# A change to a kernel

A Trainium2 kernel in raw Bass. Each change is traced through the code before it is run; then its result is given, and at the end why.

## The inputs

From the reference program:

~~~python
kernel_name = 'mk_prb_d2_jaxref_r8_f9c1cd'
~~~

The reference program's inputs, by name, type and shape:

~~~text
L0_attn_x: float32 [32, 256, 128]
L0_attn_Wq: float32 [128, 128]
L0_attn_bq: float32 [128]
L0_attn_Wdown: float32 [128, 32]
L0_attn_bdown: float32 [32]
L0_attn_Wup: float32 [32, 256]
L0_attn_bup: float32 [256]
L0_attn_Wout: float32 [128, 128]
L0_attn_bout: float32 [128]
L0_ffn_W_gate: float32 [128, 8]
L0_ffn_W_in: float32 [8, 128, 512]
L0_ffn_b_in: float32 [8, 512]
L0_ffn_W_out: float32 [8, 512, 128]
L0_ffn_b_out: float32 [8, 128]
L1_attn_W_in: float32 [128, 384]
L1_attn_b_in: float32 [384]
L1_attn_k0: float32 [1, 128, 128]
L1_attn_k1: float32 [1, 128, 128]
L1_attn_gamma: float32 [128]
L1_attn_beta: float32 [128]
L1_attn_W_out: float32 [128, 128]
L1_attn_b_out: float32 [128]
L1_ffn_gate_w: float32 [8, 128]
L1_ffn_w1: float32 [8, 128, 512]
L1_ffn_b1: float32 [8, 512]
L1_ffn_w2: float32 [8, 512, 128]
L1_ffn_b2: float32 [8, 128]
~~~

## The kernel

This version passes the check below. Parts that the changes do not touch are left out, as marked.

~~~python
import concourse.bass as bass
from concourse import mybir
from contextlib import ExitStack
P = 128
BATCH, TIME, D = 32, 256, 128
BLKS = TIME // P
NT = BATCH * BLKS
H, DH = 16, 8
LAT = 32
E, HID = 8, 512
MK = HID // P
FT = 256
FR = FT // P
NF = 2 * NT * P // FT + E - 1
# ... lines 15 to 19 left out
TAPS = 128
SCALE = float(DH) ** -0.5
EPS = 1e-5
BIG = 3.0e38
C_ID, C_TRI, C_R8, C_THR, C_IOTA = 0, P, 2 * P, 2 * P + E, 2 * P + E + NT * P // FT
# ... lines 25 to 27 left out
R_END = 1024
B_QKV, B_O0, B_IN1, B_O1, B_END = 0, 3 * D, 4 * D, 7 * D, 8 * D
WCAT = HID + MK * D + MK
NPAIR = NT // 2
NG = NT // 4
OWN = 11
T_FIRST = 10
QKV_APART = T_FIRST + 2
def tiles_of(b):
    f0, f1 = (7 * (b - T_FIRST + i) // 2 for i in range(2))
    return [f for f in range(max(f0, 0), min(f1, NF))]
FIRST = ((0, 16), (16, 32), (32, NT))
LAST_STEP = max(NPAIR + 2, T_FIRST + 2 * NF // 7)
def mixed_layers(nc, x, consts, w128, w32, rows, moe0, bout0, moe1, bout1, kpad0, kpad1, out):
# ... lines 42 to 45 left out
    with ctx:
        def sb(name, shape, dt=fp32):
            return ctx.enter_context(nc.sbuf_tensor(name, shape, dt))
        def sem(name):
            return ctx.enter_context(nc.semaphore(name))
        def dram(name, shape, dt=fp32):
            return nc.dram_tensor(name, shape, dt, kind="Internal").ap()
        sorted_x = [dram(f"sorted_x{n}", (NFILL * FILL * P, DR)) for n in range(2)]
# ... lines 54 to 59 stand in the diff
        BG = sb("BG", [P, 16384])
        FF = sb("FF", [P, 8736])
        TPB = sb("TPB", [P, 3072 + FILL * DR])
        cst = sb("cst", [P, C_END])
        w1s = sb("w1s", [P, W_END])
        w3s = sb("w3s", [LAT, LAT + 2 * D + P - LAT + 1])
        ones = sb("ones", [P, P])
        bdn = sb("bdn", [LAT, P])
# ... lines 68 to 74 stand in the diff
        stats = sb("stats", [P, NT, 6])
        mean = sb("mean", [P, NT])
        rstd = sb("rstd", [P, NT])
        rhn = sb("rhn", [P, NT])
        rawv = sb("rawv", [P, NT])
        shift = sb("shift", [P, NT])
        var = sb("var", [P, NT])
        sdev = sb("sdev", [P, NT])
        tmp = sb("tmp", [P, NT])
        wt = sb("wt", [P, 2, NT])
        small = sb("small", [P, 6, E])
        best = sb("best", [P, 6, NT])
        idx = sb("idx", [P, 2, NT], u32)
        eid = sb("eid", [P, NFL], i32)
        yidx = sb("yidx", [P, 4, FR], u32)
        tags = sb("tags", [P, 2, NT], u32)
        ident = cst[:, C_ID:C_ID + P]
        tri = cst[:, C_TRI:C_TRI + P]
        rank8 = cst[:, C_R8:C_R8 + E]
        thr = cst[:, C_THR:C_THR + NTHR]
        iota = cst[:, C_IOTA:C_IOTA + NFL]
        prod = BG[:, 0:8192].rearrange("p (s n) -> p s n", s=2)
        prodv = BG[:, 8192:12288]
        xp = BG[:, 12288:13312].rearrange("p (s n) -> p s n", s=4)
        S = BG[:, 13312:14336].rearrange("p (s n) -> p s n", s=2)
        Mx = BG[:, 14336:14368]
        Sm = BG[:, 14368:14400]
        Rc = BG[:, 14400:14432]
        O = BG[:, 14432:14688]
        On = BG[:, 14688:15456].rearrange("p (s n) -> p s n", s=3)
# ... lines 105 to 114 stand in the diff
        X2 = X[:, :, :].rearrange("p j d -> p (j d)")
        Vj = V.rearrange("p (d j) -> p j d", j=NT)
        VX1j = BG[:, :].rearrange("p (d j) -> p j d", j=NT)
        X2j = X2.rearrange("p (d j) -> p j d", j=NT)
        Yr = [Y0, Y0]
# ... lines 120 to 125 left out
        rt = [FF[:, i * 512:(i + 1) * 512].rearrange("p (j e) -> p j e", e=E) for i in range(9)]
        rcmp = FF[:, 5120:5120 + NFL * E]
        rws = TPB[0:1, 0:R_END]
# ... lines 129 to 132 left out
        ps = [ctx.enter_context(nc.psum_tensor(f"ps{i}", [P, 512], fp32)) for i in range(8)]
        psH = ps[0:4]
        psT, psY, psQ, psA = ps[4:8]
        psC = [psQ, psA]
        psS = [psH[2], psH[3]]
        psP = psA
        s_x = [sem(f"x_loaded{i}") for i in range(4)]
        s_cst = sem("weights_loaded")
        s_w3 = sem("kv_weights_loaded")
        s_set = sem("setup_done")
# ... lines 143 to 148 stand in the diff
        s_v = sem("vector_step")
        s_bf = sem("bout_loaded")
        s_bo3st = sem("bout_parts_stored")
        s_var = sem("variance_ready")
        s_rstd = sem("std_ready")
# ... lines 154 to 191 left out
        s_resst = sem("x1_stored")
        s_resld = sem("x1_loaded")
# ... lines 194 to 199 left out
        s_cmm = sem("conv_psum")
        s_cev = sem("conv_ready")
        s_cg = sem("conv_gathered")
# ... lines 203 to 213 left out
        moe, bout_d, kpad = [moe0, moe1], [bout0, bout1], [kpad0, kpad1]
        YW = 8 * 2 * D
        def qkv_bank(m, t):
            return (psT, psY)[t] if m < QKV_APART else psQ
        def wait(eng, s, n):
            if n > 0:
                eng.wait_ge(s, n)
        def qk_product(eng, b, t, h0=0, n=H):
# ... lines 222 to 224 left out
            return eng.tensor_tensor(
                prod[:, b % 2, o:o + n * D].rearrange("p (h g e) -> p h g e", h=n, g=H),
                q[:, :, None, :].to_broadcast([P, n, H, DH]), k[:, None, :, :].to_broadcast([P, n, H, DH]), ALU.mult)
        @block.sync
        def _(sp):
            for c in range(4):
                k, b0 = c // 2, (c % 2) * 16
                sp.dma_start(X[:, c * 16:(c + 1) * 16, :], x_v[:, k, b0:b0 + 16, :]).then_inc(s_x[c], 16)
            xt_pairs = xt_d.rearrange("g p (h n) -> g h p n", h=2)
            def fill(layer, c):
                sp.dma_start(fill_v[layer][c, :, :], pat).then_inc(s_zf[layer], 16)
            def load_xp(m):
                wait(sp, s_qps, 2 * (m - 4) + 2)
                sp.dma_start(xp[:, m % 4, :], xt_pairs[m // 2, m % 2, :, :]).then_inc(s_xp[m % 4], 16)
            sp.wait_ge(s_pat, 1)
            for c in range(NFILL - NG):
                fill(0, c)
            for g in range(NG):
                sp.wait_ge(s_xt, g + 1)
                sp.dma_start(xt_d[g, :, :], xT0[:, g % 8, :]).then_inc(s_xtst[g % 8], 16)
                fill(0, NFILL - NG + g)
                if g == 1:
                    for s in range(2):
                        sp.wait_ge(s_xtst[s], 16)
                    for m in range(4):
                        load_xp(m)
            for s in range(8):
                sp.wait_ge(s_xtst[s], 16 * (NG // 8))
            def load_rows(layer, f):
                G = layer * NF + f
                sp.dma_start(xs[:, G % 4, :, :].rearrange("p r n -> p (r n)"), sx_v[layer][f, :, :])\
                    .then_inc(s_xs[G % 4], 16)
            def load_weights(layer, f):
                G = layer * NF + f
                e = sp.value_load(eid[0:1, f:f + 1], min_val=0, max_val=E - 1)
                sp.dma_start(wc[:, G % 4, :], moe[layer][ds(e, 1), :, :].rearrange("a p n -> p (a n)"))\
                    .then_inc(s_w[G % 4], 16)
                sp.dma_start(bo[0:3, G % 4, :], bo3_d[layer][:, ds(e * D, D)]).then_inc(s_w[G % 4], 16)
            def first_tiles(layer):
                sp.wait_ge(s_route, layer + 1)
                for f in range(4):
                    load_weights(layer, f)
                sp.wait_ge(s_sc, 16 * 2 * NT * (layer + 1))
                for f in range(4):
                    load_rows(layer, f)
            def tile_ahead(layer, f):
                sp.wait_ge(s_yev, layer * NF + f - 3)
                load_rows(layer, f)
                load_weights(layer, f)
            def load_outputs(layer):
                for s in range(4):
                    last = max(G for G in range((layer + 1) * NF) if G % 4 == s)
                    sp.wait_ge(s_ysc[s], 32 * (last // 4 + 1))
                for i in range(8):
                    if layer == 0 and i == 0:
                        sp.wait_ge(s_sub, NPAIR)
                    if layer == 1 and i == 0:
                        sp.wait_ge(s_cg, NG)
                    wait(sp, s_comb, 8 * layer + i - 3 if i >= 4 else 0)
                    sp.dma_start(Yr[layer][:, i % 4, :, :].rearrange("p c n -> p (c n)"),
                                 y_v[layer][:, i * YW:(i + 1) * YW]).then_inc(s_yl[i % 4], 16)
            sp.wait_ge(s_bo3st, 32)
            for m in range(4, T_FIRST + 4):
# ... lines 288 to 291 left out
            for b in range(T_FIRST, LAST_STEP + 1):
                if b + 4 < NPAIR:
# ... lines 294 to 298 left out
            for i in range(8):
                sp.wait_ge(s_comb, i + 1)
                sp.dma_start(res_d[:, i * 1024:(i + 1) * 1024], X2[:, i * 1024:(i + 1) * 1024]).then_inc(s_resst, 16)
            def conv_matrices(cv):
                for n in range(D // 8):
                    N = 16 * cv + n
                    wait(sp, s_cmm, N - 2)
                    if N == 2:
                        sp.wait_ge(s_pps, NT)
                    src = bass.AP(kpad[cv].tensor, n * (8 * 3 * TAPS) + cv, [[1, P], [3 * TAPS, 8], [1, 2 * P]])
                    sp.dma_start(tp[N % 3], src).then_inc(s_tp[N % 3], 16)
            sp.wait_ge(s_zf[1], 16 * NFILL)
# ... lines 311 to 322 stand in the diff
                sp.wait_ge(s_oev, 2 * i + 2)
                sp.wait_ge(s_comb, 8 + i + 1)
                k, b0 = i // 4, (i % 4) * 8
                sp.dma_start(out_v[:, k, b0:b0 + 8, :], R[:, 8 * i:8 * i + 8, :]).then_inc(s_out, 16)
            sp.wait_ge(s_out, 16 * 8)
            for n in range(2):
                sp.wait_ge(s_zf[n], 16 * NFILL)
        @block.gpsimd
        def _(pool):
            psteps = [0]
            def plink(ins):
                psteps[0] += 1
                ins.then_inc(s_pst, 1)
                pool.wait_ge(s_pst, psteps[0])
            plink(pool.memset(pat, 0.0))
# ... lines 338 to 352 stand in the diff
                for k in range(2):
                    wait(pool, s_sc, 16 * NT * (2 * layer + k))
                    pool.tensor_copy(XN[:, :, D + 1], wt[:, k, :])
                    plink(pool.tensor_copy(XN[:, :, D].bitcast(u32), tags[:, k, :]))
                    for j in range(NT):
# ... lines 358 to 368 left out
            for b in range(OWN - 1, LAST_STEP + 1):
                late = [f - 3 for f in tiles_of(b) if f >= 3]
                if b + 1 < NPAIR:
# ... lines 372 to 378 left out
                scatter_outputs(0, f)
            scatter(1)
            for f in range(NF):
                scatter_outputs(1, f)
        @block.scalar
# ... lines 384 to 393 stand in the diff
                if layer == 0:
                    wait(act, s_gate, G - 7)
                    wait(act, s_xtst[g % 8], 16 * (g // 8))
                    act.copy(xT0[:, g % 8, :], psH[g % 2][:, :]).then_inc(s_xt, 1)
                else:
                    wait(act, s_gate, G - 1)
                    act.copy(xT[:, g % 2, :], psH[g % 2][:, :]).then_inc(s_xt, 1)
            def std_dev(n, src, j0, j1):
                act.wait_ge(s_var, n)
                act.activation(sdev[:, j0:j1], src[:, j0:j1], ACT.Sqrt).then_inc(s_rstd, 1)
            def rows_T(layer, f):
                G = layer * NF + f
                act.wait_ge(s_XT, G + 1)
                wait(act, s_H, 2 * (G - 2) + 2)
                act.copy(xsT[:, G % 2, :], psT[:, 0:FT]).then_inc(s_xsT, 1)
            def gelus(layer, f):
                G = layer * NF + f
                wait(act, s_Y, G - 1)
                for m in range(MK):
                    if m % 2 == 0:
                        act.wait_ge(s_H, 2 * G + 1 + m // 2)
                    g = act.activation(hT[:, G % 2, m, :], psH[2 * (G % 2) + m // 2][:, (m % 2) * FT:(m % 2 + 1) * FT],
                                       ACT.Gelu, bias=wc[:, G % 4, HID + MK * D + m:HID + MK * D + m + 1])
                g.then_inc(s_gelu, 1)
            def expert_evac(layer, f):
                G = layer * NF + f
                act.wait_ge(s_Y, G + 1)
                wait(act, s_ysc[G % 4], 32 * (G // 4))
                act.copy(yidx[:, G % 4, :], xs[:, G % 4, :, D].bitcast(u32))
                for r in range(FR):
                    t = act.activation(ys[:, G % 4, r * D:(r + 1) * D], psY[:, r * D:(r + 1) * D], ACT.Copy,
                                       scale=xs[:, G % 4, r, D + 1:D + 2])
                t.then_inc(s_yev, 1)
            def evac_qkv(m, t):
                bank = qkv_bank(m, t)
                act.wait_ge(s_qps, 2 * m + t + 1)
                if t == 0:
                    wait(act, s_pv, m - 3)
                if m < OWN:
                    if t == 0:
                        wait(act, s_own, m - 1)
                    for dst, c in ((psH[m % 2][:, t * D:(t + 1) * D], 0), (qkv[:, m % 4, t, D:2 * D], D)):
                        act.copy(dst.rearrange("p (e h) -> p e h", e=DH),
                                 bank[:, c:c + D].rearrange("p (h e) -> p e h", e=DH))
                    act.copy(qkv[:, m % 4, t, 2 * D:3 * D], bank[:, 2 * D:3 * D]).then_inc(s_qkv, 1)
                else:
                    act.copy(qkv[:, m % 4, t, :], bank[:, 0:3 * D]).then_inc(s_qkv, 1)
            def pair_heads(b):
                act.wait_ge(s_ot, b + 1)
                wait(act, s_ao, b)
                act.copy(OT, psQ[:, 0:256]).then_inc(s_otsb, 1)
            def pair_exp(b):
# ... lines 446 to 462 stand in the diff
                    evac_qkv(m, t)
            act.wait_ge(s_rin, 1)
            act.activation(best[:, 4, :], best[:, 4, :], ACT.Exp).then_inc(s_ex, 1)
            for b in range(LAST_STEP + 1):
                tiles = tiles_of(b)
                if b == T_FIRST:
                    rows_T(0, 0)
                    rows_T(0, 1)
                for c in range(max(len(tiles), 3)):
                    if c < len(tiles):
                        gelus(0, tiles[c])
                    if c == 0 and 3 <= b < NPAIR + 3:
# ... lines 475 to 488 stand in the diff
                std_dev(4 + q, var, 16 * q, 16 * q + 16)
                if q > 0:
# ... lines 491 to 502 stand in the diff
                s = g % 2
                act.wait_ge(s_htr, g + 1)
                wait(act, s_pps, 4 * (g - 2) + 4)
                if g < 2:
                    act.wait_ge(s_gate, 2 * NG)
                aff = dict(scale=w1s[:, W_GAM:W_GAM + 1], bias=w1s[:, W_BET:W_BET + 1])
                act.activation(xT[:, s, :], psH[s][:, :], ACT.Identity, **aff)
                act.activation(xTr[:, s, :].rearrange("p (k n) -> p k n", k=4),
                               psH[s][:, :].rearrange("p (k n) -> p k n", k=4)[:, :, ::-1],
                               ACT.Identity, **aff).then_inc(s_hT, 1)
            affine(0)
            for g in range(NG):
                if g + 1 < NG:
                    affine(g + 1)
                if g == 0:
# ... lines 518 to 520 left out
                    act.wait_ge(s_resst, 16 * 8)
                for j in range(4 * g, 4 * g + 4):
                    act.wait_ge(s_pps, j + 1)
                    act.copy(VX1j[:, j, :], psH[2 + j % 2][:, 0:2 * D])
                    act.copy(X2j[:, j, :], psH[2 + j % 2][:, 2 * D:3 * D]).then_inc(s_pev, 1)
# ... lines 526 to 534 left out
            def out_T(g):
                act.wait_ge(s_ctr, g + 1)
                wait(act, s_ops, g - 1)
                act.copy(xT[:, g % 2, :], psH[g % 2][:, :]).then_inc(s_cT, 1)
            for g in range(NG):
                out_T(g)
        @block.tensor
        def _(pe):
            pe.wait_ge(s_cst, 48)
            pe.wait_ge(s_w3, 16)
            pe.wait_ge(s_set, 1)
            def key_value(row):
                kv = row.rearrange("p (g e) -> p g e", g=H)
                return ((0, kv[:, :, 0:DH]), (D, kv[:, :, DH:2 * DH].rearrange("p g e -> p e g")))
            for c0, w in key_value(w3s[:, P:P + 2 * D]):
# ... lines 550 to 573 stand in the diff
                    pe.wait_ge(s_qkv, 2 * NPAIR)
                def gates(g):
                    pe.wait_ge(s_xt, NG * layer + g + 1)
                    for k in range(4):
                        j = 4 * g + k
                        bank, c0 = (psQ, j * E) if j < 48 else (psA, (j - 48) * E)
                        n = min(P, 512 - c0)
                        src = xT0[:, g % 8, :] if layer == 0 else xT[:, g % 2, :]
                        t = pe.matmul(bank[:, c0:c0 + n], src[:, k * P:(k + 1) * P],
                                      w1s[:, wg:wg + n], start=True, stop=True)
                    t.then_inc(s_gate, 1)
                for g in range(NG):
                    pe.wait_ge(s_xn, NG * layer + g + 1)
                    wait(pe, s_xt, NG * layer + g - 1)
                    for k in range(4):
                        t = pe.transpose(psH[g % 2][:, k * P:(k + 1) * P], XN[:, 4 * g + k, 0:D], ident)
# ... lines 590 to 592 left out
                gates(NG - 1)
            def route_counts(layer):
                pe.wait_ge(s_rank, layer + 1)
                pe.matmul(psA[:, 0:E], tri, small[:, 0, :], start=True, stop=True)
                pe.matmul(psA[:, E:2 * E], ones[:, :], small[:, 0, :], start=True, stop=True).then_inc(s_tot, 1)
            def rows_X(layer, f):
                G = layer * NF + f
                pe.wait_ge(s_xs[G % 4], 16 * (G // 4 + 1))
                wait(pe, s_xsT, G)
# ... lines 602 to 604 left out
            def hidden(layer, f):
# ... lines 606 to 608 left out
                wait(pe, s_gelu, G - 1)
                if G < 2:
                    pe.wait_ge((s_own, s_sub)[G], OWN)
                for m in range(MK):
                    t = pe.matmul(psH[2 * (G % 2) + m // 2][:, (m % 2) * FT:(m % 2 + 1) * FT],
# ... lines 614 to 616 left out
            def expert_out(layer, f):
                G = layer * NF + f
                pe.wait_ge(s_gelu, G + 1)
                wait(pe, s_yev, G)
                pe.matmul(psY[:, 0:FT].rearrange("p (r d) -> p r d", r=FR), ones3[:, :],
                          bo[:, G % 4, None, :].to_broadcast([P, FR, D]), start=True, stop=False)
                for r in range(FR):
                    for m in range(MK):
                        t = pe.matmul(psY[:, r * P:(r + 1) * P], hT[:, G % 2, m, r * P:(r + 1) * P],
# ... lines 626 to 628 left out
            def heads_T(b):
                pe.wait_ge(s_on, b + 1)
                pe.wait_ge(s_qkv, 2 * min(b + 5, NPAIR))
                wait(pe, s_xup, b)
                for t in range(2):
                    i = pe.transpose(psQ[:, t * P:(t + 1) * P], On[:, b % 3, t * P:(t + 1) * P], ident)
# ... lines 635 to 641 stand in the diff
                                  w1s[:, W_O0:W_O0 + D], start=False, stop=(t == 1))
                i.then_inc(s_ao, 1)
            def sum_products(b):
                pe.wait_ge(s_own, b + 1)
                wait(pe, s_sub, b - 1)
# ... lines 647 to 651 left out
            def qkv_tile(m, t):
                bank = qkv_bank(m, t)
                if t == 0:
                    pe.wait_ge(s_xp[m % 4], 16 * (m // 4 + 1))
                if m < QKV_APART:
                    wait(pe, s_qkv, 2 * m - 1 + t)
                else:
# ... lines 659 to 670 stand in the diff
            route_counts(0)
            sum_products(0)
            pe.wait_ge(s_route, 1)
            for b in range(LAST_STEP + 1):
                tiles = tiles_of(b)
                if b == T_FIRST:
                    pe.wait_ge(s_qkv, 2 * QKV_APART)
                    rows_X(0, 0)
                for c in range(max(len(tiles), 3)):
                    if c == 1 and 3 <= b < NPAIR + 3:
# ... lines 681 to 687 left out
                    if c == 0 and 3 <= b < NPAIR + 3:
                        heads_T(b - 3)
                    if c == 2 and b + 2 < NPAIR:
# ... lines 691 to 695 left out
                    if c == 2 and b + 2 < NPAIR:
                        qkv_tile(b + 2, 1)
            transposes_and_gates(1, W_G1)
            def hn_T(g):
                pe.wait_ge(s_hg, g + 1)
                wait(pe, s_hT, g - 1)
                for k in range(4):
                    t = pe.transpose(psH[g % 2][:, k * P:(k + 1) * P], xg[:, g % 2, k * P:(k + 1) * P], ident)
                t.then_inc(s_htr, 1)
            def project(g):
                pe.wait_ge(s_hT, g + 1)
# ... lines 707 to 713 stand in the diff
                    t.then_inc(s_pps, 1)
            hn_T(0)
            for g in range(NG):
                if g == 3:
                    route_counts(1)
                if g + 1 < NG:
# ... lines 720 to 722 left out
            def convolution(cv):
                diag = P if cv == 0 else 0
                for n in range(D // 8):
                    N = 16 * cv + n
                    pe.wait_ge(s_tp[N % 3], 16 * (N // 3 + 1))
                    wait(pe, s_cev, N - 1)
                    for k in range(8):
                        col, bank = 512 * n + 64 * k, psC[n % 2]
                        n0, n1 = (2 * NT, NT + NT // 2) if k < 7 else (NT, NT // 2)
                        c0 = k * NT + NT // 2
                        pe.matmul(bank[:, k * NT:k * NT + n0], tp[N % 3][:, k, diag:diag + P], V[:, col:col + n0],
                                  start=True, stop=False)
                        t = pe.matmul(bank[:, c0:c0 + n1], tp[N % 3][:, k, P - diag:2 * P - diag], V[:, col:col + n1],
# ... lines 736 to 739 left out
            pe.wait_ge(s_cev, 16)
# ... lines 741 to 749 left out
            def out_tiles_T(g):
                pe.wait_ge(s_cg, g + 1)
                wait(pe, s_cT, g - 1)
                for k in range(4):
                    t = pe.transpose(psH[g % 2][:, k * P:(k + 1) * P], X[:, 4 * g + k, :], ident)
                t.then_inc(s_ctr, 1)
            def out_project(g):
# ... lines 757 to 763 stand in the diff
                                  w1s[:, W_O1:W_O1 + D], start=False, stop=(k == 3))
                t.then_inc(s_ops, 1)
            out_tiles_T(0)
            for g in range(NG):
                if g + 1 < NG:
# ... lines 769 to 771 left out
        def _(dve):
# ... lines 773 to 777 left out
            def link(ins):
                dve.wait_ge(s_v, mark(ins))
            def stats_of(src, j0, j1, loads=False):
                for j in range(j0, j1):
                    if loads and j % 16 == 0:
                        dve.wait_ge(s_x[j // 16], 16)
                    t = dve.bn_stats(stats[:, j, :], src[:, j, :])
                link(t)
            def variance(j0, j1):
                me, qe, mo, qo = (stats[:, j0:j1, i] for i in (1, 2, 4, 5))
                mn, rv, vr, tm = (a[:, j0:j1] for a in (mean, rawv, var, tmp))
                dve.tensor_tensor(mn, me, mo, ALU.add)
                link(dve.tensor_tensor(tm, me, mo, ALU.subtract))
                dve.tensor_tensor(rv, qe, qo, ALU.add)
                link(dve.tensor_tensor(tm, tm, tm, ALU.mult))
                dve.tensor_scalar(mn, mn, 0.5, None, ALU.mult)
                link(dve.tensor_scalar(tm, tm, 0.25, None, ALU.mult))
                link(dve.scalar_tensor_tensor(out=rv, in0=rv, scalar=1.0 / D, in1=tm, op0=ALU.mult, op1=ALU.add))
                dve.tensor_scalar(vr, rv, 1.0, EPS, ALU.mult, ALU.add).then_inc(s_var, 1)
            def inverse_root(dst, src, n, j0, j1):
                ds_, sr, tm, sd = (a[:, j0:j1] for a in (dst, src, tmp, sdev))
                dve.wait_ge(s_var, n)
# ... lines 800 to 802 left out
            def newton(r, v, t):
                link(dve.tensor_tensor(t, r, r, ALU.mult))
                link(dve.tensor_tensor(t, t, v, ALU.mult))
                link(dve.tensor_scalar(t, t, -0.5, 1.5, ALU.mult, ALU.add))
                link(dve.tensor_tensor(r, r, t, ALU.mult))
            def normalise(j0, j1):
                for j in range(j0, j1):
                    t = dve.tensor_scalar(XN[:, j, 0:D], X[:, j, :], mean[:, j:j + 1], rstd[:, j:j + 1],
                                          ALU.subtract, ALU.mult)
                    if j % 4 == 3:
                        t.then_inc(s_xn, 1)
            rt_L, oh1, oh2, t0, _, Mk, C, rt_X = rt[0:8]
# ... lines 815 to 818 left out
            def be(ap):
                return ap[:, None, :].to_broadcast([P, NT, E])
            def route_scores(layer):
                dve.wait_ge(s_gate, NG * (layer + 1))
                dst = rt_L if layer == 0 else rt_X
                dve.tensor_copy(dst[:, 0:48, :], psQ[:, 0:48 * E].rearrange("p (j e) -> p j e", e=E))
                link(dve.tensor_copy(dst[:, 48:NT, :], psA[:, 0:16 * E].rearrange("p (j e) -> p j e", e=E)))
                if layer == 1:
                    link(dve.tensor_reduce(m1, rt_X, AX.X, ALU.max))
                    link(dve.tensor_tensor(rt_X, rt_X, bt(m1, E), ALU.subtract))
                    dve.sem_inc(s_rin, 1)
            def route_softmax():
                dve.wait_ge(s_ex, 2)
                link(dve.tensor_reduce(m1, rt_X, AX.X, ALU.add))
                link(dve.reciprocal(m2, m1))
                link(dve.tensor_tensor(rt_L, rt_X, bt(m2, E), ALU.mult))
            def route_best(n):
                m, k, oh = ((m1, k1, oh1), (m2, k2, oh2))[n]
                link(dve.tensor_reduce(m, rt_L, AX.X, ALU.max))
                link(dve.tensor_tensor(t0, rt_L, bt(m, E), ALU.is_equal))
                link(dve.tensor_tensor(t0, t0, be(rank8), ALU.mult))
                link(dve.tensor_reduce(k, t0, AX.X, ALU.max))
                link(dve.tensor_tensor(oh, be(rank8), bt(k, E), ALU.is_equal))
                if n == 0:
                    link(dve.scalar_tensor_tensor(out=rt_L, in0=oh, scalar=-BIG, in1=rt_L, op0=ALU.mult, op1=ALU.add))
            def route_weights(layer):
                if layer == 0:
                    dve.wait_ge(s_ex, 1)
                    link(dve.tensor_scalar(tb, ta, 1.0, None, ALU.add))
                    link(dve.reciprocal(wt[:, 0, :], tb))
                    link(dve.tensor_tensor(wt[:, 1, :], ta, wt[:, 0, :], ALU.mult))
                else:
                    link(dve.tensor_tensor(ta, m1, m2, ALU.add))
                    link(dve.tensor_scalar(ta, ta, 1e-9, None, ALU.add))
# ... lines 853 to 855 left out
            def route_ranks(layer):
                if layer == 0:
                    link(dve.tensor_tensor(ta, m2, m1, ALU.subtract))
                    dve.sem_inc(s_rin, 1)
                link(dve.tensor_tensor(Mk, oh1, oh2, ALU.add))
                for e in range(E):
                    sc = dve.tensor_tensor_scan(C[:, :, e], ones[:, 0:NT], Mk[:, :, e], 0.0, ALU.mult, ALU.add)
                link(sc)
                dve.tensor_copy(small[:, 0, :], C[:, NT - 1, :]).then_inc(s_rank, 1)
            def route_offsets(layer):
                dve.wait_ge(s_tot, layer + 1)
                link(dve.tensor_copy(small[:, 1:3, :].rearrange("p a e -> p (a e)"), psA[:, 0:2 * E]))
                cmp = rcmp[:, 0:E * NTHR].rearrange("p (e q) -> p e q", e=E)
                link(dve.tensor_tensor(cmp, tot[:, :, None].to_broadcast([P, E, NTHR]),
                                       thr[:, None, :].to_broadcast([P, E, NTHR]), ALU.is_gt))
                link(dve.tensor_reduce(nt, cmp, AX.X, ALU.add))
                link(dve.tensor_tensor_scan(end, ones[:, 0:E], nt, 0.0, ALU.mult, ALU.add))
                link(dve.tensor_tensor(off, end, nt, ALU.subtract))
                link(dve.tensor_scalar(off, off, float(FT), -1.0, ALU.mult, ALU.add))
                link(dve.tensor_tensor(off, off, base, ALU.add))
                link(dve.tensor_tensor(C, C, be(off), ALU.add))
            def route_rows():
                for k, oh in ((0, oh1), (1, oh2)):
                    link(dve.tensor_tensor(t0, C, oh, ALU.mult))
                    link(dve.tensor_reduce(ta, t0, AX.X, ALU.add))
                    link(dve.tensor_copy(idx[:, k, :], ta))
                dve.sem_inc(s_rows, 1)
                ecmp = rcmp[:, 0:NFL * E].rearrange("p (f e) -> p f e", e=E)
                link(dve.tensor_tensor(ecmp, iota[:, :, None].to_broadcast([P, NFL, E]),
                                       end[:, None, :].to_broadcast([P, NFL, E]), ALU.is_ge))
                ef = rt_L.rearrange("p j e -> p (j e)")[:, 0:NFL]
                link(dve.tensor_reduce(ef, ecmp, AX.X, ALU.add))
                dve.tensor_scalar(eid[:, :], ef, float(E - 1), None, ALU.min).then_inc(s_route, 1)
            def own_product(b):
                dve.wait_ge(s_qkv, 2 * b + 2)
                n = DH // 2
                for t in range(2):
                    for e0 in (0, n):
                        q = psH[b % 2][:, t * D + e0 * H:t * D + (e0 + n) * H].rearrange("p (e h) -> p e h", e=n)
                        k = qkv[:, b % 4, t, D + e0 * H:D + (e0 + n) * H].rearrange("p (e g) -> p e g", e=n)
                        o = t * 2048 + e0 * H * H
                        i = dve.tensor_tensor(
                            prod[:, b % 2, o:o + n * H * H].rearrange("p (e h g) -> p e h g", e=n, h=H),
                            q[:, :, :, None].to_broadcast([P, n, H, H]), k[:, :, None, :].to_broadcast([P, n, H, H]),
                            ALU.mult)
                i.then_inc(s_own, 1)
            def scores(b):
# ... lines 903 to 906 left out
                else:
                    dve.wait_ge(s_pp, 2 * (b - OWN) + 2)
                    link(dve.tensor_reduce(S[:, b % 2, :], prod[:, b % 2, :].rearrange("p (n d) -> p n d", d=DH),
                                           AX.X, ALU.add))
                    raw = S3
                wait(dve, s_sub, b)
                link(dve.tensor_reduce(Mx, raw, AX.X, ALU.max))
                dve.tensor_tensor(S3, raw, Mx[:, :, None].to_broadcast([P, 2 * H, H]), ALU.subtract).then_inc(s_sub, 1)
            def add_heads(b):
                dve.wait_ge(s_ao, b + 1)
                xv = X[:, 2 * b:2 * b + 2, :].rearrange("p a d -> p (a d)")
                dve.tensor_tensor(xv, xv, psQ[:, 0:256], ALU.add).then_inc(s_xup, 1)
            def weighted(b):
                dve.wait_ge(s_exp, b + 1)
                summed = mark(dve.tensor_reduce(Sm, psP[:, :].rearrange("p (n g) -> p n g", g=H), AX.X, ALU.add))
                for t in range(2):
                    v = qkv[:, b % 4, t, 2 * D:3 * D].rearrange("p (e g) -> p e g", e=DH)
                    for h0 in (0, H // 2):
                        n, o, so = H // 2, t * 2048 + h0 * D, t * 256 + h0 * H
                        i = dve.tensor_tensor(
# ... lines 927 to 929 left out
                            v[:, None, :, :].to_broadcast([P, n, DH, H]), ALU.mult)
# ... lines 931 to 936 left out
                reduced = mark(dve.tensor_reduce(O, prodv.rearrange("p (n g) -> p n g", g=H), AX.X, ALU.add))
                dve.wait_ge(s_v, max(inverted, reduced))
                wait(dve, s_ot, b - 2)
                dve.tensor_tensor(On[:, b % 3, :].rearrange("p (n e) -> p n e", e=DH), O.rearrange("p (n e) -> p n e", e=DH),
                                  Rc[:, :, None].to_broadcast([P, 2 * H, DH]), ALU.mult).then_inc(s_on, 1)
            def combine(layer, dst, i):
                dve.wait_ge(s_yl[i % 4], 16 * (2 * layer + i // 4 + 1))
                y = Yr[layer][:, i % 4, :, :]
                dv = dst[:, 8 * i:8 * i + 8, :]
                link(dve.tensor_tensor(dv, dv, y[:, :, D:2 * D], ALU.add))
                dve.tensor_tensor(dv, dv, y[:, :, 0:D], ALU.add).then_inc(s_comb, 1)
# ... lines 948 to 961 stand in the diff
                stats_of(X, *FIRST[n], loads=True)
                variance(*FIRST[n])
            def first_rows(n):
                newton(*inverse_root(rstd, var, n + 1, *FIRST[n]))
                normalise(*FIRST[n])
# ... lines 967 to 972 stand in the diff
            dve.tensor_copy(wqkv[:, D:3 * D], psT[:, 0:2 * D]).then_inc(s_set, 1)
            first_stats(2)
            first_rows(2)
            route_scores(0)
            route_best(0)
# ... lines 978 to 982 left out
            for s in range(8):
                dve.wait_ge(s_xtst[s], 16 * (NG // 8))
            own_product(0)
            dve.wait_ge(s_bo3st, 32)
            for b in range(NPAIR + 1):
                if b + 1 < OWN:
                    own_product(b + 1)
                if b < NPAIR:
# ... lines 991 to 993 left out
            for b in range(NPAIR - 2, NPAIR):
                add_heads(b)
            dve.wait_ge(s_xup, NPAIR)
            for q in range(4):
                for i in (2 * q, 2 * q + 1):
                    combine(0, X, i)
                c = slice(16 * q, 16 * q + 16)
# ... lines 1001 to 1012 stand in the diff
                for k in range(4):
                    j = 4 * g + k
                    t = dve.tensor_scalar(xg[:, g % 2, k * D:(k + 1) * D], XN[:, j, 0:D], rhn[:, j:j + 1], None, ALU.mult)
                t.then_inc(s_hg, 1)
            routing = {1: lambda: (route_scores(1), route_softmax()), 2: lambda: route_best(0),
                       3: lambda: route_best(1), 4: lambda: (route_ranks(1), route_weights(1)),
                       5: lambda: route_offsets(1), 6: route_rows}
            for g in range(NG):
# ... lines 1021 to 1023 left out
            def conv_gate(cv, n, gate):
                dve.wait_ge(s_cmm, 16 * cv + n + 1)
                sl = slice(512 * n, 512 * n + 512)
                dve.tensor_tensor(V[:, sl], psC[n % 2][:, :], gate[:, sl], ALU.mult).then_inc(s_cev, 1)
            dve.wait_ge(s_pev, NT)
            for n in range(D // 8):
# ... lines 1030 to 1042 stand in the diff
                dve.tensor_tensor(rv, rv, psH[2 + g % 2][:, :], ALU.add).then_inc(s_oev, 1)
            for i in range(8):
                block_out(2 * i)
                block_out(2 * i + 1)
                dve.wait_ge(s_oev, 2 * i + 2)
                combine(1, R, i)
def kernel(**inputs):
# ... lines 1050 to 1054 left out
    consts = _np.concatenate([
        _np.eye(P), _np.triu(_np.ones((P, P)), 1), _np.tile(_np.arange(E, 0, -1), (P, 1)),
        _np.tile(FT * _np.arange(NTHR), (P, 1)), _np.tile(_np.arange(NFL), (P, 1)),
        -1.0 * (_np.arange(P)[:, None] >= [[1, 2]])], 1).astype(_np.float32)
    def experts(w_in, b_in, w_out):
        return _np.concatenate([w_in, w_out.reshape(E, MK, P, D).transpose(0, 2, 1, 3).reshape(E, P, MK * D),
                                b_in.reshape(E, MK, P).transpose(0, 2, 1)], 2)
    def padded(k):
        return _np.pad(k, ((0, 0), (TAPS, TAPS)))
    arrays = {
# ... lines 1065 to 1070 left out
        "rows": _np.concatenate([a["L0_attn_bq"], a["L0_attn_bup"], a["L0_attn_bout"], a["L1_attn_b_in"],
# ... lines 1072 to 1086 left out
~~~

## The check

Each version is built for the chip and then run in the instruction-level simulator with its race detector on. The run must end, and the outputs must be finite and agree with the reference within bounds. A version can fail by a data race, a semaphore race, a deadlock, NaN or inf, wrong values, a read of memory that it has not written, or a refusal by the build. The simulator fills memory that was never written with NaN and refuses most reads of bytes that still belong to an earlier tile. The race detector takes semaphore waits and drains, with what follows from them, as order. Queue order serves between TensorE's matmuls and transposes, except in the row-tile case below; on another engine it does not order a compute instruction's write after an earlier compute instruction's read, whatever the distance. It also counts as data races, when nothing orders them, two engines on one PSUM bank and 32-partition quadrant, reads included; two matmuls from different row tiles of one tiling mode into one bank and quadrant; and two Pool instructions in which different Q7 cores both read or both write the same 16 partitions, the cores being counted from each operand's start partition. A wait on an engine's compute instruction covers its earlier compute instructions. Most reads of SBUF or PSUM bytes last written under another tensor's name are refused, padding included.

## Change 1, to the kernel above

~~~diff
--- before.py
+++ after.py
@@ -54,6 +54,7 @@
         y_d = [dram(f"y_tok{n}", (2 * TOKS + FILL * P, D)) for n in range(2)]
         xt_d = dram("xt_d", (NG, P, 4 * P))
         bo3_d = [dram(f"bo3_{n}", (3, E * D), bf16) for n in range(2)]
+        b3_d = dram("b3_d", (3, B_END), bf16)
         res_d = dram("res_d", (P, NT * D))
         X = sb("X", [P, NT, D])
         XN = sb("XN", [P, NT, DR])
@@ -68,7 +69,6 @@
         wqkv = sb("wqkv", [P, 3 * D])
         b3 = sb("b3", [P, B_END], bf16)
         ones3 = sb("ones3", [P, P], bf16)
-        ones96 = sb("ones96", [P, P], bf16)
         bo = sb("bo", [P, 4, P], bf16)
         xg = sb("xg", [P, 2, 4 * P])
         xT = sb("xT", [P, 2, 4 * P])
@@ -105,10 +105,12 @@
         OT = BG[:, 15456:15712]
         Y0 = BG[:, 0:8192].rearrange("p (s c n) -> p s c n", s=4, c=8)
         xT0 = BG[:, 0:4096].rearrange("p (s n) -> p s n", s=8)
-        boutf = BG[0:E, 8192:8448]
-        rest = BG[0:E, 8448:8704]
-        bout3 = BG[0:E, 8704:9088].bitcast(bf16).rearrange("p (i n) -> p i n", i=3)
-        minus = BG[:, 9088:9152].bitcast(bf16)
+        biasf = BG[0:E, 8192:8576]
+        biasr = BG[0:E, 8576:8960]
+        bias3 = BG[0:E, 8960:9536].bitcast(bf16).rearrange("p (i n) -> p i n", i=3)
+        kvf = BG[0:1, 9536:9792]
+        kvr = BG[0:1, 9792:10048]
+        kv3 = BG[0:1, 10048:10432].bitcast(bf16).rearrange("p (i n) -> p i n", i=3)
         V = BG[:, 0:8192]
         X1 = BG[:, 8192:16384]
         R = X1.rearrange("p (j d) -> p j d", d=D)
@@ -143,6 +145,9 @@
         s_wps = sem("fused_weights_psum")
         s_bps = sem("bias_psum")
         s_b3 = sem("bias_parts_ready")
+        s_b3set = sem("bias_parts_cleared")
+        s_b3st = sem("bias_parts_stored")
+        s_kv = sem("key_value_bias_ready")
         s_pst = sem("pool_part_step")
         s_pat = sem("fill_pattern_ready")
         s_zf = [sem(f"sorted_x{n}_filled") for n in range(2)]
@@ -311,12 +316,13 @@
             conv_matrices(0)
             sp.wait_ge(s_route, 2)
             conv_matrices(1)
-            sp.wait_ge(s_cev, 16)
-            sp.wait_ge(s_resst, 16 * 8)
-            for i in range(8):
-                sp.dma_start(X1[:, i * 1024:(i + 1) * 1024], res_d[:, i * 1024:(i + 1) * 1024]).then_inc(s_resld, 16)
             first_tiles(1)
             for f in range(4, NF):
+                if f == 8:
+                    sp.wait_ge(s_resst, 16 * 8)
+                if 8 <= f < 16:
+                    i = f - 8
+                    sp.dma_start(X1[:, i * 1024:(i + 1) * 1024], res_d[:, i * 1024:(i + 1) * 1024]).then_inc(s_resld, 16)
                 tile_ahead(1, f)
             load_outputs(1)
             for i in range(8):
@@ -338,15 +344,26 @@
             pool.iota(patr[:, :, D].bitcast(u32), [[1, FILL]], base=2 * TOKS, channel_multiplier=FILL).then_inc(s_pat, 1)
             for k in range(2):
                 pool.iota(tags[:, k, :], [[2, NT]], base=k, channel_multiplier=2 * NT)
-            pool.wait_ge(s_bf, 32)
-            plink(pool.tensor_copy(bout3[:, 0, :], boutf))
-            plink(pool.tensor_tensor(rest, boutf, bout3[:, 0, :], ALU.subtract))
-            plink(pool.tensor_copy(bout3[:, 1, :], rest))
-            plink(pool.tensor_tensor(rest, rest, bout3[:, 1, :], ALU.subtract))
-            plink(pool.tensor_copy(bout3[:, 2, :], rest))
+            def split(dst, src, left):
+                plink(pool.tensor_copy(dst[:, 0, :], src))
+                plink(pool.tensor_tensor(left, src, dst[:, 0, :], ALU.subtract))
+                plink(pool.tensor_copy(dst[:, 1, :], left))
+                plink(pool.tensor_tensor(left, left, dst[:, 1, :], ALU.subtract))
+                plink(pool.tensor_copy(dst[:, 2, :], left))
+            pool.wait_ge(s_bf, 48)
+            split(bias3, biasf, biasr)
+            rows_d = b3_d.rearrange("i (r d) -> r i d", d=D)
+            for r0, r1 in ((0, 1), (3, E)):
+                pool.dma_start(rows_d[r0:r1, :, :], bias3[r0:r1, :, 0:D]).then_inc(s_b3st, 16)
+            pool.wait_ge(s_kv, 1)
+            split(kv3, kvf, kvr)
+            pool.dma_start(b3_d[:, D:3 * D].rearrange("(a i) n -> a i n", a=1), kv3).then_inc(s_b3st, 16)
             for layer in range(2):
-                pool.dma_start(bo3_d[layer].rearrange("i (e d) -> e i d", e=E), bout3[:, :, layer * D:(layer + 1) * D])\
+                pool.dma_start(bo3_d[layer].rearrange("i (e d) -> e i d", e=E), bias3[:, :, (1 + layer) * D:(2 + layer) * D])\
                     .then_inc(s_bo3st, 16)
+            pool.wait_ge(s_b3set, 1)
+            pool.wait_ge(s_b3st, 48)
+            pool.dma_start(b3[0:3, :], b3_d).then_inc(s_b3, 16)
             def scatter(layer):
                 pool.wait_ge(s_rows, layer + 1)
                 pool.wait_ge(s_zf[layer], 16 * NFILL)
@@ -384,10 +401,11 @@
         def _(act):
             act.dma_start(w3s[:, :], w32).then_inc(s_w3, 16)
             act.dma_start(rws, rows).then_inc(s_cst, 16)
+            act.dma_start(biasf[:, 0:D], rows.rearrange("a (r d) -> (a r) d", d=D)).then_inc(s_bf, 16)
             act.dma_start(cst[:, :], consts).then_inc(s_cst, 16)
             act.dma_start(w1s[:, :], w128).then_inc(s_cst, 16)
             for layer in range(2):
-                act.dma_start(boutf[:, layer * D:(layer + 1) * D], bout_d[layer]).then_inc(s_bf, 16)
+                act.dma_start(biasf[:, (1 + layer) * D:(2 + layer) * D], bout_d[layer]).then_inc(s_bf, 16)
             def copy_xT(layer, g):
                 G = layer * NG + g
                 act.wait_ge(s_tr, G + 1)
@@ -446,17 +464,12 @@
                 act.wait_ge(s_sub, b + 1)
                 wait(act, s_pv, b)
                 act.activation(psP[:, :], S[:, b % 2, :], ACT.Exp, scale=SCALE).then_inc(s_exp, 1)
-            def bias_part(i):
-                act.wait_ge(s_bps, i + 1)
-                r = slice(32 * i, 32 * i + 1)
-                act.copy(b3[r, 0:384], psY[r, 0:384])
-                act.copy(b3[r, 384:896], psH[2][r, :])
-                act.copy(b3[r, 896:1024], psH[3][r, 0:128]).then_inc(s_b3, 1)
-            for i in range(3):
-                bias_part(i)
-            for n, (j0, j1) in enumerate(FIRST):
-                std_dev(n + 1, var, j0, j1)
-            for g in range(NG):
+            std_dev(1, var, *FIRST[0])
+            std_dev(2, var, *FIRST[1])
+            for g in range(4):
+                copy_xT(0, g)
+            std_dev(3, var, *FIRST[2])
+            for g in range(4, NG):
                 copy_xT(0, g)
             for m in range(2):
                 for t in range(2):
@@ -475,14 +488,14 @@
                         pair_heads(b - 3)
                     if c == 2 and b + 2 < NPAIR:
                         evac_qkv(b + 2, 0)
+                    if c == (1 if b < T_FIRST else 2) and b < NPAIR:
+                        pair_exp(b)
                     if c < len(tiles) and tiles[c] > 0:
                         expert_evac(0, tiles[c] - 1)
                     if c < len(tiles) and tiles[c] + 2 < NF:
                         rows_T(0, tiles[c] + 2)
                     if c < len(tiles) and tiles[c] == NF - 1:
                         expert_evac(0, NF - 1)
-                    if c == 1 and b < NPAIR:
-                        pair_exp(b)
                     if c == 2 and b + 2 < NPAIR:
                         evac_qkv(b + 2, 1)
             for q in range(4):
@@ -491,12 +504,13 @@
                     for g in range(4 * q - 4, 4 * q):
                         copy_xT(1, g)
                 act.wait_ge(s_shift, q + 1)
+                if q == 3:
+                    std_dev(8, tmp, 0, NT)
                 for j in range(16 * q, 16 * q + 16):
                     t = act.activation(XN[:, j, 0:D], X[:, j, :], ACT.Identity, scale=rstd[:, j:j + 1],
                                        bias=shift[:, j:j + 1])
                     if j % 4 == 3:
                         t.then_inc(s_xn, 1)
-            std_dev(8, tmp, 0, NT)
             for g in range(12, 16):
                 copy_xT(1, g)
             def affine(g):
@@ -550,24 +564,10 @@
                 t = pe.matmul(psT[:, c0:c0 + D], w3s[:, 0:P], w, start=True, stop=True)
             t.then_inc(s_wps, 1)
             one = ones[0:1, :]
-            def bias_rows(i):
-                wait(pe, s_b3, i)
-                def less(out, c0, n):
-                    return pe.matmul(out, minus, b3[:, c0:c0 + n], start=False, stop=True)
-                def row(out, c0, n):
-                    t = pe.matmul(out, one, rws[:, c0:c0 + n], start=True, stop=(i == 0))
-                    return t if i == 0 else less(out, c0, n)
-                row(psY[:, 0:D], 0, D)
-                for (c0, w), (_, r) in zip(key_value(w3s[:, P:P + 2 * D]), key_value(rws[:, D:3 * D])):
-                    out = psY[:, D + c0:2 * D + c0]
-                    pe.matmul(out, one, r, start=True, stop=False)
-                    pe.matmul(out, bdn[:, :], w, start=False, stop=(i == 0))
-                    if i > 0:
-                        less(out, D + c0, D)
-                row(psH[2][:, :], 3 * D, 4 * D)
-                row(psH[3][:, 0:D], 7 * D, D).then_inc(s_bps, 1)
-            for i in range(3):
-                bias_rows(i)
+            for (c0, w), (_, r) in zip(key_value(w3s[:, P:P + 2 * D]), key_value(rws[:, D:3 * D])):
+                pe.matmul(psY[:, c0:c0 + D], one, r, start=True, stop=False)
+                t = pe.matmul(psY[:, c0:c0 + D], bdn[:, :], w, start=False, stop=True)
+            t.then_inc(s_bps, 1)
             def transposes_and_gates(layer, wg):
                 if layer == 1:
                     pe.wait_ge(s_xup, NPAIR)
@@ -635,7 +635,7 @@
                 i.then_inc(s_ot, 1)
             def heads_out(b):
                 pe.wait_ge(s_otsb, b + 1)
-                pe.matmul(psQ[:, 0:256].rearrange("p (t d) -> p t d", t=2), ones96[:, :],
+                pe.matmul(psQ[:, 0:256].rearrange("p (t d) -> p t d", t=2), ones3[:, :],
                           b3[:, None, B_O0:B_O0 + D].to_broadcast([P, 2, D]), start=True, stop=False)
                 for t in range(2):
                     i = pe.matmul(psQ[:, t * P:(t + 1) * P], OT[:, t * P:(t + 1) * P],
@@ -659,12 +659,12 @@
                     pe.wait_ge(s_qkv, 2 * m + t)
                     if t == 0:
                         wait(pe, s_xup, m - 4)
-                pe.matmul(bank[:, 0:3 * D], ones96[:, :], b3[:, B_QKV:B_QKV + 3 * D], start=True, stop=False)
+                pe.matmul(bank[:, 0:3 * D], ones3[:, :], b3[:, B_QKV:B_QKV + 3 * D], start=True, stop=False)
                 pe.matmul(bank[:, 0:3 * D], xp[:, m % 4, t * P:(t + 1) * P], wqkv[:, :], start=False, stop=True)\
                     .then_inc(s_qps, 1)
             transposes_and_gates(0, W_G0)
             pe.wait_ge(s_set, 2)
-            pe.wait_ge(s_b3, 3)
+            pe.wait_ge(s_b3, 16)
             for m in range(2):
                 for t in range(2):
                     qkv_tile(m, t)
@@ -707,7 +707,7 @@
                 for k in range(4):
                     wait(pe, s_pev, 4 * g + k - 1)
                     bank = psH[2 + k % 2]
-                    pe.matmul(bank[:, 0:3 * D], ones96[:, :], b3[:, B_IN1:B_IN1 + 3 * D], start=True, stop=False)
+                    pe.matmul(bank[:, 0:3 * D], ones3[:, :], b3[:, B_IN1:B_IN1 + 3 * D], start=True, stop=False)
                     for q, src in ((0, xT), (2, xT), (1, xTr)):
                         t = pe.matmul(bank[:, q * D:(q + 1) * D], src[:, g % 2, k * P:(k + 1) * P],
                                       w1s[:, W_IN1 + q * D:W_IN1 + (q + 1) * D], start=False, stop=(q == 1))
@@ -757,7 +757,7 @@
                 pe.wait_ge(s_cT, g + 1)
                 wait(pe, s_oev, g - 1)
                 bank = psH[2 + g % 2]
-                pe.matmul(bank[:, :].rearrange("p (k d) -> p k d", k=4), ones96[:, :],
+                pe.matmul(bank[:, :].rearrange("p (k d) -> p k d", k=4), ones3[:, :],
                           b3[:, None, B_O1:B_O1 + D].to_broadcast([P, 4, D]), start=True, stop=False)
                 for k in range(4):
                     t = pe.matmul(bank[:, k * P:(k + 1) * P], xT[:, g % 2, k * P:(k + 1) * P],
@@ -948,14 +948,10 @@
                 dve.wait_ge(s_comb, 8 * layer + i + 1)
             dve.memset(ones[:, :], 1.0)
             dve.memset(b3[:, :], 0.0)
-            for a in (bo[:, :, :], ones3[:, :], ones96[:, :], minus):
+            for a in (bo[:, :, :], ones3[:, :]):
                 i = dve.memset(a, 0.0)
             link(i)
-            dve.memset(ones3[0:3, :], 1.0)
-            for i in range(3):
-                dve.memset(ones96[32 * i:32 * i + 1, :], 1.0)
-            for i in range(2):
-                dve.memset(minus[32 * i:32 * i + 1, 32 * (i + 1):P], -1.0)
+            dve.memset(ones3[0:3, :], 1.0).then_inc(s_b3set, 1)
             dve.wait_ge(s_w3, 16)
             dve.tensor_copy(bdn[:, :], w3s[:, P + 2 * D:P + 2 * D + 1].to_broadcast([LAT, P])).then_inc(s_set, 1)
             def first_stats(n):
@@ -967,6 +963,8 @@
             first_stats(0)
             first_stats(1)
             first_rows(0)
+            dve.wait_ge(s_bps, 1)
+            dve.tensor_copy(kvf, psY[0:1, 0:2 * D]).then_inc(s_kv, 1)
             first_rows(1)
             dve.wait_ge(s_wps, 1)
             dve.tensor_copy(wqkv[:, 0:D], w1s[:, W_Q:W_Q + D])
@@ -1001,12 +999,12 @@
                 stats_of(X, 16 * q, 16 * q + 16)
                 variance(16 * q, 16 * q + 16)
                 newton(*inverse_root(rstd, var, 4 + q, 16 * q, 16 * q + 16))
+                if q == 3:
+                    link(dve.tensor_tensor(rhn[:, :], rstd[:, :], rstd[:, :], ALU.mult))
+                    link(dve.tensor_tensor(rhn[:, :], rhn[:, :], rawv[:, :], ALU.mult))
+                    dve.tensor_scalar(var[:, :], rhn[:, :], 1.0, EPS, ALU.mult, ALU.add).then_inc(s_var, 1)
                 dve.scalar_tensor_tensor(out=shift[:, c], in0=mean[:, c], scalar=-1.0, in1=rstd[:, c],
                                          op0=ALU.mult, op1=ALU.mult).then_inc(s_shift, 1)
-            link(dve.tensor_tensor(rhn[:, :], rstd[:, :], rstd[:, :], ALU.mult))
-            link(dve.tensor_tensor(rhn[:, :], rhn[:, :], rawv[:, :], ALU.mult))
-            link(dve.tensor_scalar(var[:, :], rhn[:, :], 1.0, EPS, ALU.mult, ALU.add))
-            dve.sem_inc(s_var, 1)
             newton(*inverse_root(rhn, var, 8, 0, NT))
             def hn_group(g):
                 wait(dve, s_htr, g - 1)
@@ -1030,13 +1028,13 @@
                 conv_gate(0, n, X1)
             for n in range(D // 8):
                 conv_gate(1, n, X2)
+            for g in range(NG):
+                dve.tensor_copy(X[:, 4 * g:4 * g + 4, :], Vj[:, 4 * g:4 * g + 4, :]).then_inc(s_cg, 1)
             dve.wait_ge(s_resld, 128)
             for i in range(8):
                 rv = R[:, 8 * i:8 * i + 8, :]
                 t = dve.tensor_tensor(rv, rv, XN[:, 8 * i:8 * i + 8, 0:D], ALU.add)
             link(t)
-            for g in range(NG):
-                dve.tensor_copy(X[:, 4 * g:4 * g + 4, :], Vj[:, 4 * g:4 * g + 4, :]).then_inc(s_cg, 1)
             def block_out(g):
                 dve.wait_ge(s_ops, g + 1)
                 rv = R[:, 4 * g:4 * g + 4, :].rearrange("p a d -> p (a d)")
~~~

### Trace

1. Hunks in order.
- DRAM `b3_d` (3, 1024) bf16 is added; SBUF `ones96` is removed.
- BG views `boutf`, `rest`, `bout3`, `minus` give way to `biasf` 8192:8576, `biasr` 8576:8960, `bias3` 8960:9536, `kvf` 9536:9792, `kvr` 9792:10048 and `kv3` 10048:10432.
- New semaphores are `s_b3set`, `s_b3st` and `s_kv`.
- SP: the X1 reload moves from before `first_tiles(1)` to f = 8..15, and its `s_cev` wait goes.
- Pool: `split`, stores to `b3_d` and `bo3_d`, and a load of `b3[0:3]`.
- ACT: one more `biasf` load, `bias_part` removed, `std_dev(3)` after four `copy_xT`, `pair_exp` moved, `std_dev(8)` moved.
- PE: only the key/value bias goes to psY; `ones3` replaces `ones96`; `s_b3` is awaited at 16.
- DVE: memsets reduced, `kvf` copied from psY, the `rhn` block moved into q == 3, and the `s_cg` copies moved ahead of `dve.wait_ge(s_resld, 128)` and `link(t)`.

2. Do the new BG views have the right sizes? `bias3` is 3*384 bf16 = 576 fp32 words, 8960 to 9536. `kv3` is 3*256 bf16 = 384 words, 10048 to 10432. No overlap arises. `rows` viewed as (8, 128) fills `biasf[:, 0:D]`, and two bout loads fill 128:384. Three DMAs raise `s_bf` to 48, matching `pool.wait_ge(s_bf, 48)`.

3. Is all of `b3_d` written before `b3[0:3, :]` is loaded? Row blocks 0 and 3..7 come from `bias3`, and columns 128:384 from `kv3`. Together they cover 0..1023. Each of the three DMAs adds 16, and the load waits `s_b3st` at the full 48. The zeroing of `b3` precedes `link(i)` and the `s_b3set` increment, which the Pool awaits. `ones3` has ones on rows 0..2 and `b3` is zero below row 2, so the matmul gives the sum of the three parts.

4. Is `kvf` right and ordered? PE writes psY columns 0:128 and 128:256, and `t` of the last matmul raises `s_bps`. DVE waits for 1, reads `psY[0:1, 0:2 * D]`, then raises `s_kv`. PE does not write psY again until `qkv_tile(0, 1)`, which sits behind `s_b3` at 16, hence behind the Pool's `s_kv` wait. The bank does not collide. In `split`, each Pool step is held by `plink`.

5. Can the start deadlock? `first_rows(0)` needs `std_dev(1)` and raises `s_xn` to 4, so the four `copy_xT` calls for g = 0..3 can finish before `std_dev(3)`. DVE reaches `first_stats(2)` after `first_rows(1)`, which needs only `std_dev(2)`. The DVE wait for `s_bps` depends on PE work behind `s_set` 1, already raised. The chain moves.

6. Does the moved `pair_exp(b)` close a cycle for b >= 10? It now follows `evac_qkv(b+2, 0)` in c == 2. That evacuation waits `s_pv` at b - 1, meaning earlier pairs only, and PE's tile waits `s_xup` at b - 2, also earlier. The loop always has c == 2, since its length is at least 3. Some lines of the PE, Pool and DVE loops are left out; the printed waits show no cycle.

7. Is the `rhn` block still ordered? At q == 3 the `newton` links finish `rstd` and `tmp`. The write of `var` raises `s_var` to 8, and `inverse_root(rhn, var, 8, ...)` waits for it. ACT's `std_dev(8, tmp, ...)` runs after `s_shift` 4, which DVE raises without needing ACT. No loop forms.

8. Can the X1 reload overtake the reads of X1 by `conv_gate(0, n, X1)`? The wait `sp.wait_ge(s_cev, 16)` is gone. But `conv_matrices(1)` at N = 31 waits `s_cmm` at 29, so matmul group N = 28 is complete, and that group waited `s_cev` at 27. All sixteen gates of convolution 0 are therefore complete. `s_resst` is awaited before i = 0. The reload is safe.

9. What holds the moved copies `dve.tensor_copy(X[:, 4 * g:4 * g + 4, :], Vj[:, 4 * g:4 * g + 4, :])`? The hunk is contiguous: they directly follow `conv_gate(1, n, X2)`. Each gate does `dve.tensor_tensor(V[:, sl], psC[n % 2][:, :], gate[:, sl], ALU.mult).then_inc(s_cev, 1)`. The last, n = 15, waits `s_cmm` at 32; group N = 31 waited `s_cev` at 30. That covers gates numbered 0..29 only, leaving N = 30 and N = 31, which write V columns 7168:7680 and 7680:8192.

10. Do those bytes meet the copies? `Vj` is `V.rearrange("p (d j) -> p j d", j=NT)`, so element (j, d) is column 64*d + j. Copy g = 0 reads j = 0..3 for every d. For d = 112..127 these are columns 7168..8131, exactly the two uncovered gates' output. No `link`, `s_v` wait or `s_cev` wait stands between. The Trainium skill's VectorE page says the per-op DRAIN does not make a same-engine read-after-write safe.

11. The write side: gate n = 15 reads `X2` columns 7680:8192, which is X for j = 60..63, and copy g = 15 writes those same tiles. Gate n = 14 reads j = 56..59, written by copy g = 14. Queue order on VectorE does not order a write after an earlier read. No copy waits for anything.

12. Did anything in the old order hold these? `link(t)` after the R additions waited on a later DVE instruction, which covers every earlier one, the last two gates included. The move puts the copies before that wait, so the cover is lost. `s_resld` at 128 also stands after them now.

13. Does the earlier copy damage anything else? PE's `out_tiles_T` waits `s_cg`, and `load_outputs(1)` waits `s_cg` at 16 before overwriting V. The R addition reads R and XN only and is linked before `block_out`. These hold.

14. Weighing: the bias path, the reload and the reordered ACT work close on printed waits. The `s_cg` copies read V and overwrite X with nothing ordering them after gates N = 30 and 31. This is present on every schedule, and no earlier fault was found. The forecast is a data race reported at the first copy of V into X.

Verdict before the run: it fails with a data race (chance of passing: 5 in 100).

### Result

The version failed with a data race.

~~~text
RaceCondition: Single-core race (core 0)
READ(BG) without proper synchronization with prior op WRITE(BG) which is DVE instruction #926, but this READ is only synchronized with DVE instructions through #925.
Prior Instruction I-15091 : DVE TensorTensor wait:S[conv_psum]>=31 out=[dt.float32@BG_set+7168:[[16384, 128], [1, 512]]] in=[dt.float32@ps6_set:[[512, 128], [1, 512]], dt.float32@X_set+7168:[[8192, 128], [1, 512]]] op=AluOpType.mult  update:S[conv_ready]++1
Current Instruction I-15094 : DVE TensorCopy out=[dt.float32@X_set:[[8192, 128], [1, 512]]] in=[dt.float32@BG_set:[[16384, 128], [1, 4], [64, 128]]]  update:S[conv_gathered]++1
~~~

## Trying a fix

Steps 9 to 12 found this. I-15091, DVE #926, waits for conv_psum 31, so it is gate N = 30, writing BG from 7168. I-15094, copy g = 0, is ordered only through #925. One wait for all 32 gates covers these reads and the X overwrites.

~~~diff
--- before.py
+++ after.py
@@ -1029,4 +1029,5 @@
             for n in range(D // 8):
                 conv_gate(1, n, X2)
+            dve.wait_ge(s_cev, 32)
             for g in range(NG):
                 dve.tensor_copy(X[:, 4 * g:4 * g + 4, :], Vj[:, 4 * g:4 * g + 4, :]).then_inc(s_cg, 1)
~~~

Two convolutions of 16 gates each raise `s_cev` to exactly 32, so the wait can be met and covers every gate before any copy reads V or overwrites X. The gates depend on none of the copies, so no cycle arises. X's stores precede the gates through `s_resst` and `s_pev`. The remaining risk is a hidden fault in the moved reload, or in the left-out lines of the second expert layer. Chance of passing: 88 in 100.

The patched version passed the check.

The run confirms that the wait orders the copies behind the last gates and that the check finds no second fault; the patched version was not run on a chip. It cures the fault without extra order: copy g = 0 reads columns that each gate writes, so all 32 are needed. Every moved hunk stays: the copies still stand ahead of the `s_resld` wait and the R additions.

## Why change 1 failed

Queue order alone does not make a read-after-write on VectorE safe, by the message and the VectorE page. Before the change, `link(t)` stood ahead of the copies, and its wait on a later DVE instruction covered every gate.

Chip harm is unclear. The page measured stale reads just behind the writer; one intervening op removes them. Gate n = 15 separates the reported pair, but directly precedes the first copy. No run shows the chip.

The trace in hindsight. The forecast was right. Steps 9 and 10 decided it, and step 12 named the lost cover correctly. One clause is false: step 7 says that DVE raises `s_shift` 4 without needing ACT, but at q == 3 `inverse_root` slices `sdev`, which ACT's `std_dev(7, ...)` writes. ACT issues that call before it waits for `s_shift` 4, so step 7's conclusion that no loop forms still holds. The result names only gate n = 14 and the first copy; step 11's overwrite of `X` was not reported, and the wait in the patched version orders it as well. Step 8's closing of the reload, recounted, holds: `s_cmm` at 29, then `s_cev` at 27, covers all sixteen gates of convolution 0. Step 6 rested partly on left-out loop lines.

To carry over. When DVE work is moved ahead of a `link`, recount which earlier DVE instructions the remaining waits cover; a wait reached through PE's double-buffered banks leaves the last two gates open.
